# A change to a kernel

A Trainium2 kernel in raw Bass. Each change is traced through the code before it is run; then its result is given, and at the end why.

## The inputs

From the reference program:

~~~python
kernel_name = 'mk_conv_preact_d4_conv_nchw32_r4_dac04b'
~~~

The reference program's inputs, by name, type and shape:

~~~text
x: float32 [16, 32, 64, 64]
L0_conv_weight: float32 [32, 32, 3, 3]
L0_conv_bias: float32 [32]
L1_conv_weight_ih: float32 [96, 96]
L1_conv_bias_ih: float32 [96]
L1_conv_weight_hh: float32 [96, 32]
L1_conv_bias_hh: float32 [96]
L2_conv_w_real: float32 [32, 32, 16, 16]
L2_conv_w_imag: float32 [32, 32, 16, 16]
L3_conv_kernel_re: float32 [32, 32, 64, 33]
L3_conv_kernel_im: float32 [32, 32, 64, 33]
L3_conv_bias: float32 [32, 1, 1]
~~~

## The kernel

This version passes the check below. Parts that the changes do not touch are left out, as marked.

~~~python
import numpy as np
import concourse.bass as bass
from concourse import mybir
from contextlib import ExitStack
F32 = mybir.dt.float32
ALU = mybir.AluOpType
ACT = mybir.ActivationFunctionType
B, C, H, W = 16, 32, 64, 64
HM = 4
H4 = H // HM
P = HM * C
ROWS = H4 * W
KW = W // 2
NYQ = W // 2 + 1
PADK = NYQ + 1
MODES = 16
GB = 4
NG = B // GB
TILE = 2 * HM * B
XT = 2 * B
# ... lines 21 to 26 left out
def constants():
# ... lines 28 to 31 left out
    ident = np.eye(P)
# ... lines 33 to 41 left out
    row = 4 * (2 * (j // 8) + j % 2) + (j // 2) % 4
    ih = np.stack([np.stack([cos, sin], 1), np.stack([-sin, cos], 1)], 1)[:, :, :, row].reshape(P, P)
# ... lines 44 to 50 left out
    parts = dict(ident=ident, fw=fw.reshape(P, -1), fh=fh.reshape(P, -1), ih=ih, iw=iw)
    return group.astype(np.float32), {k: v.astype(np.float32) for k, v in parts.items()}
KEPT_COLS = dict(ident=P, ih=P, iw=2 * W)
FORWARD_COLS = dict(fw=4 * PADK, fh=2 * H)
def program(nc, x, conv_w, conv_b, scan_wi, scan_wh, scan_b, w2, w3, w9, out_b, group_d, const_d, out):
    ctx = ExitStack()
    with ctx:
        def sem(name):
            return ctx.enter_context(nc.semaphore(name))
        def sb(name, cols):
            return ctx.enter_context(nc.sbuf_tensor(name, [P, cols], F32))
        image = sb("image", B * ROWS)
        spec = sb("spec", 2 * H * 4 * XT)
# ... lines 64 to 68 left out
        conv_m = matrices[:, nf:nf + 5 * P]
        scan_m = matrices[:, nf + 5 * P:nf + 14 * P]
        group_m = matrices[:, nf + 14 * P:nf + 15 * P]
        small = sb("small", 560)
        psum = ctx.enter_context(nc.psum_tensor("psum", [P, 8, 512], F32))
        cm = {}
        for buf, widths in ((kept, KEPT_COLS), (forward_m, FORWARD_COLS)):
            at = 0
            for k, n in widths.items():
                cm[k] = buf[:, at:at + n]
                at += n
        at = [0]
        def sm(n):
            at[0] += n
            return small[:, at[0] - n:at[0]]
        bn = sm(32 * 6)
# ... lines 85 to 87 left out
        sq0, var0, rstd_in0, sq1, var1, rstd_in1 = [bn[:, 128 + 4 * i:132 + 4 * i] for i in range(6)]
        mv = sm(32)
        gs = sm(32)
        sq = sm(16)
        mean, rstd, shift = sm(16), sm(16), sm(16)
        energy = sm(16)
        delta = sm(16)
        primed = sm(1)
        var, rstd_in = sm(16), sm(16)
# ... lines 97 to 103 stand in the diff
        HB = B * H4 // 2
        off = 4 * H4 * PADW
        def scan_buf():
            nonlocal off
            off += HB
            return spec[:, off - HB:off]
        state = [scan_buf() for _ in range(2)]
        upper_e = spec[:, off:off + 4 * HB]
# ... lines 112 to 120 stand in the diff
        by_h = work[:, 8192:8192 + C * 4 * PADK]
        w2_m = work[:, 12544:16640]
        diag = [work[:, i * CHUNK_T * PLANES:(i + 1) * CHUNK_T * PLANES] for i in range(4)]
        w3_m = [w2_m[:, 1024 * i:1024 + 1024 * i] for i in range(4)]
        spec9 = conv_m[:, 0:16 * XT]
        squares = [diag[3][:, CHUNK * (i + 1):CHUNK * (i + 2)] for i in range(4)] \
            + [scan_m[:, CHUNK * (i % 2):CHUNK * (i % 2) + CHUNK] for i in range(4)]
        l2_copy = diag[3][:, 0:CHUNK]
        nyq = matrices[:, 0:2 * H * B]
# ... lines 130 to 135 left out
        conv_w_in, scan_w_in, group_in, const_in = map(sem, ("conv_w_in", "scan_w_in", "group_in", "const_in"))
        conv_b_in, small_in = sem("conv_b_in"), sem("small_in")
        w2_in = sem("w2_in")
        w3_in = [sem(f"w3_in{i}") for i in range(4)]
        conv_zeroed, scan_zeroed, pads_zeroed, eps_set = map(sem, ("conv_zeroed", "scan_zeroed", "pads_zeroed", "eps_set"))
        table_in = sem("table_in")
        half0, half1 = sem("half0"), sem("half1")
        carried = sem("carried")
        stat0, stat1 = sem("stat0"), sem("stat1")
        sum0, sum1 = sem("sum0"), sem("sum1")
        dev0, dev1 = sem("dev0"), sem("dev1")
# ... lines 147 to 156 stand in the diff
        reset_done = [sem(f"reset_done{h}") for h in range(2)]
        pre_ready = [sem(f"pre_ready{h}") for h in range(2)]
        keep_ready = [sem(f"keep_ready{h}") for h in range(2)]
        mix_ready = [sem(f"mix_ready{h}") for h in range(2)]
        added = [sem(f"added{h}") for h in range(2)]
        staged = [sem(f"staged{q}") for q in range(2)]
        t_done, t_act, t_dve = sem("t_done"), sem("t_act"), sem("t_dve")
        w_done, w_act, w_dve = sem("w_done"), sem("w_act"), sem("w_dve")
        h_done, h_act, h_dve = sem("h_done"), sem("h_act"), sem("h_dve")
# ... lines 166 to 193 left out
        ds = bass.ds
        def images(j, n=GB):
            return image[:, ds(j * (GB * ROWS), n * ROWS)]
        def sc0_ready(j, u):
            return steps_all(1) if j is None and u == 0 else EXTRA0 + KGN * (1 if j is None else j + 1)
        def rows_of(buf, u):
            return buf[u % 2].rearrange("p (h w) -> p h w", w=PADW)[:, :, 1:1 + W]
        def source(j, u):
            return image[:, ds(j * (GB * ROWS) + u * ROWS, ROWS)].rearrange("p (h w) -> p h w", w=W)
        def to_cols(op, j, u, cols, *func, **kw_):
            dst = columns.rearrange("p (w b h) -> p w b h", b=B, h=H4)[:, cols, ds(j * GB + u, 1), :] \
                .rearrange("p w o h -> p (o h) w")
            src = image[:, ds(j * (GB * ROWS) + u * ROWS, ROWS)].rearrange("p (h w) -> p h w", w=W)[:, :, cols]
            return op(dst, src, *func, **kw_)
        def to_stage(copy, j, q, *func, rows_=slice(0, H4)):
# ... lines 209 to 211 left out
        def by_channel(copy, dst, n, *func):
            to = dst.rearrange("p (c m e) -> p m c e", m=P, e=2)[:, 16 * n:16 * n + 16]
            return copy(to, psum[:, n, :].rearrange("p (m c e) -> p m c e", m=16, e=2), *func)
        def to_by_h(copy, k, q, ri, *func):
            banks, chans = (2, 3) if k < 5 else (1, 2)
            at_ = (2 * k + 4) % 8
            src = psum[H * q:H * q + H, at_:at_ + banks, 0:4 * PADK * chans] \
# ... lines 219 to 222 left out
        def to_spectrum(copy, j, n, *func):
            if n < 8:
                g, t = n // 4, n % 4
                src = psum[:, n, :].rearrange("p (b r k) -> p b r k", b=GB, r=2)
                dst = spec[:, :].rearrange("p (g k t r b) -> p g t b r k", g=2, k=H, t=4, r=2)
                dst = dst[:, g, t, ds(j * GB, GB)]
            else:
                src = psum[:, 0, 0:2 * 16 * GB].rearrange("p (b r k) -> p b r k", b=GB, r=2)
                dst = spec9.rearrange("p (k r b) -> p b r k", k=16, r=2)[:, ds(j * GB, GB)]
            return copy(dst, src, *func)
        rstd_bank = psum[:, 5, 256:256 + B]
        def positive(multiply, slot, m, columns_, dev):
# ... lines 235 to 237 left out
            return multiply(dst, src, scale, ALU.mult)
        def negative(activation, slot, m):
            d = diag[slot][C * m:C * m + C, :].rearrange("p (t k q b) -> p t k q b", k=3, q=HM, b=B)
            return activation(d[:, :, 0, m, :], d[:, :, 2, m, :], ACT.Copy, scale=-1.0)
        def chunk(c):
            return spec[:, ds(c * CHUNK, CHUNK)]
        def low_result(t, m, half):
            return psum[C * t:C * t + C, 2 * half:2 * half + 2, :] \
# ... lines 246 to 249 left out
        def add_low(add, t, m, half):
            res = low_copy(m, half) if t == 3 else low_result(t, m, half)
            low = spec[C * m:C * m + C, 2 * half * CHUNK:2 * (half + 1) * CHUNK] \
                .rearrange("p (k t r b) -> p k t r b", t=4, r=2, b=B)[:, :, t]
            return add(low, low, res, ALU.add)
# ... lines 255 to 257 left out
        def to_kw(copy, k, x_, ri, *func):
            src = psum[H * x_:H * x_ + H, 2 * k:2 * k + 2, :].rearrange("p n (o r h e) -> p (n o) r h e", o=4, r=2, e=2)[:, :, ri]
# ... lines 260 to 263 left out
        def _(sp):
            for u in range(GB):
                sp.dma_start(image[:, u * ROWS:(u + 1) * ROWS], x[:, u * ROWS:(u + 1) * ROWS]).then_inc(x_first[u], 16)
            sp.wait_ge(conv_w_in, 16 * 6)
            for j in range(1, NG):
                sp.dma_start(images(j), x[:, j * GB * ROWS:(j + 1) * GB * ROWS]).then_inc(x_in[j], 16)
            sp.wait_ge(scan_zeroed, 1)
            sv = scan_m[:, :].rearrange("p (k m) -> p k m", m=P)
            for hi in range(HM):
                lo, up = max(0, hi - 1), min(HM, hi + 2)
                sp.dma_start(sv[C * hi:C * hi + C, 0:3, C * lo:C * up],
                             scan_wi[:, :, C * (lo - hi + 1):C * (up - hi + 1)]).then_inc(scan_w_in, 16)
                sp.dma_start(sv[C * hi:C * hi + C, 3:5, C * hi:C * hi + C], scan_wh[:, 0:2]).then_inc(scan_w_in, 16)
                sp.dma_start(sv[C * hi:C * hi + C, 6, C * hi:C * hi + C], scan_wh[:, 2]).then_inc(scan_w_in, 16)
            sp.dma_start(sv[P - C:P, 3:6, 0:C], scan_wi[:, :, 2 * C:3 * C]).then_inc(scan_w_in, 16)
# ... lines 279 to 304 stand in the diff
            for i in range(4):
                sp.wait_ge(l2_done, i + 1)
                sp.dma_start(w3_m[i], w3[:, i * 1024:(i + 1) * 1024]).then_inc(w3_in[i], 16)
            sp.wait_ge(mix_done, 1)
            sp.dma_start(w3_m[0], w9).then_inc(w3_in[0], 16)
            with sp.Fori(1, NCHUNK // 4) as q:
                for i in range(4):
                    sp.wait_ge(mix_done, q * 4 + (i - 2))
                    slot = (i + 1) % 4
                    sp.dma_start(w3_m[slot], w3[:, ds(q * 4096 + i * 1024, 1024)]).then_inc(w3_in[slot], 16)
            with sp.Fori(0, NG - 1) as j:
                sp.wait_ge(image_done, j * 16 + 16)
                sp.dma_start(out[:, ds(j * (GB * ROWS), GB * ROWS)], images(j)).then_inc(stored, 16)
            last = (NG - 1) * GB * ROWS
            for i in range(4):
                sp.wait_ge(image_done, (NG - 1) * 16 + 4 * (i + 1))
                band = [t[:, last:last + GB * ROWS].rearrange("p (b i m) -> p b i m", b=GB, i=4)[:, :, i] for t in (out, image)]
                sp.dma_start(band[0], band[1]).then_inc(stored, 16)
            sp.wait_ge(stored, 16 * (NG + 3))
        @block.gpsimd
        def _(pool):
            pool.dma_start(group_m[:, :], group_d).then_inc(group_in, 16)
            for hm in range(HM):
                q = slice(C * hm, C * hm + C)
                pool.dma_start(bias_c[q, :], conv_b).then_inc(conv_b_in, 16)
            for hm in range(HM):
                q = slice(C * hm, C * hm + C)
                pool.dma_start(bias_o[q, :], out_b).then_inc(small_in, 16)
                pool.dma_start(bias_s[q, :], scan_b).then_inc(small_in, 16)
            nc.gpsimd.memset(scan_m[:, :], 0.0).then_inc(scan_zeroed, 1)
            def normalise_parts(j, u, first=False):
# ... lines 336 to 338 left out
                up, lo, x_ = rows_of(upper, u), rows_of(lower, u), source(j, u)
                parts = ((slice(P - C, P), up[P - C:P, 1:H4], x_[P - C:P, 0:H4 - 1]),
                         (slice(C, 2 * C), lo[C:2 * C], x_[C:2 * C]),
                         (slice(0, C), lo[0:C, 0:H4 - 1], x_[0:C, 1:H4]))
                for i, (q, to, of) in enumerate(parts):
# ... lines 344 to 346 left out
                    nc.gpsimd.tensor_scalar(to, of, sc0[q, u:u + 1], sh0[q, u:u + 1],
                                            ALU.mult, ALU.add).then_inc(norm_pool, 1)
            pool.wait_ge(scan_zeroed, 1)
# ... lines 350 to 355 left out
            def lower_edge(h, parity):
                return edges_of(h, parity)[1].rearrange("p (b h) -> p b h", h=H4)[0:C, :, 0:H4 - 1]
            def below(buf):
                return buf.rearrange("p (b h) -> p b h", h=H4)[0:C, :, 1:H4]
            def add_state(h, w):
                col = image[:, h * (B // 2 * ROWS):(h + 1) * (B // 2 * ROWS)] \
                    .rearrange("p (n w) -> p n w", w=W)[:, :, ds(w, 1)]
                nc.gpsimd.tensor_tensor(col, col, state[h].unsqueeze(2), ALU.add).then_inc(added[h], 1)
            def scan_step(h, w, parity):
                pool.wait_ge(keep_ready[h], w)
                pool.wait_ge(mix_ready[h], w)
                nc.gpsimd.tensor_tensor(lower_edge(h, parity), below(mix[h]), below(keep[h]),
                                        ALU.subtract).then_inc(lower_ready[h], 1)
                pool.wait_ge(state_ready[h], w + 1)
                add_state(h, w)
            for h in range(2):
                pool.wait_ge(state_ready[h], 1)
                nc.gpsimd.tensor_copy(lower_edge(h, 1), below(state[h])).then_inc(lower_ready[h], 1)
                add_state(h, 0)
            with pool.Fori(0, W // 2 - 1) as i:
                for k in range(2):
                    for h in range(2):
                        scan_step(h, i * 2 + (k + 1), k)
            for h in range(2):
                scan_step(h, W - 1, 0)
# ... lines 381 to 397 left out
            for half in range(2):
                pool.wait_ge(l2_moved, HM * (half + 1))
                pool.wait_ge(sq_done, 2 * half + 3)
                for i, (t, m) in enumerate(ON_POOL):
# ... lines 402 to 421 left out
            with pool.Fori(2, NG) as j:
                pool.wait_ge(a_done, j * 8)
                nc.gpsimd.tensor_copy(ystage.rearrange("p (n b) -> p n b", b=GB),
                                      spec[:, :].rearrange("p (n b) -> p n b", b=B)[:, :, ds(j * GB, GB)]
                                      ).then_inc(ystaged, 1)
        @block.tensor
        def _(pe):
            mm = nc.tensor.matmul
            cv = conv_m[:, :].rearrange("p (k m) -> p k m", m=P)
            sv = scan_m[:, :].rearrange("p (k m) -> p k m", m=P)
            def keep_warm(n, data):
                for _ in range(n):
                    mm(psum[:, 4, 0:P], data, data, start=True, stop=True)
            def sum0_of(lo, n, need):
                pe.wait_ge(stat0, need)
                mm(psum[:, 7, 2 * lo:2 * (lo + n)], group_m[:, :], mv0[:, 2 * lo:2 * (lo + n)],
                   start=True, stop=True).then_inc(sum0, 1)
            def sum1_of(lo, n, need):
                pe.wait_ge(stat1, need)
                mm(psum[:, 6, 2 * lo:2 * (lo + n)], group_m[:, :], mv1[:, 2 * lo:2 * (lo + n)],
                   start=True, stop=True).then_inc(sum1, 1)
            def conv_group(j, first, last):
                for u in range(GB):
                    if u == 1 and not first:
                        sum1_of(0, GB, (j - 1) * KGN + steps_mean(GB))
                    if u == 3 and not last:
# ... lines 448 to 451 left out
                    for half in range(2):
# ... lines 453 to 455 left out
                        for kx in range(3):
                            for i, rows_ in enumerate(both):
                                o = slice(i * (P // 2), (i + 1) * (P // 2))
                                last_mm = mm(psum[o, n % 4, :], cv[:, kx, o], rows_[:, 8 * half:8 * half + 8, kx:kx + W],
                                             start=kx == 0, stop=kx == 2)
                        last_mm.then_inc(conv_done, 1)
                    if first and u == 0:
                        sum0_of(1, GB - 1, steps_all(1) + steps_mean(GB - 1))
            pe.wait_ge(group_in, 16)
            sum0_of(0, 1, steps_mean(1))
            pe.wait_ge(pads_zeroed, 12)
            keep_warm(WARM_X, upper_e[0:96, 0:HB])
            pe.wait_ge(conv_w_in, 16 * 6)
# ... lines 469 to 523 stand in the diff
            pe.wait_ge(const_in, 32)
            pe.wait_ge(r_gate[1], W - 1)
            keep_warm(WARM_SCAN_END, cm["ident"])
            for h in range(2):
                pe.wait_ge(z_gate[h], W - 1)
                pe.wait_ge(pre_ready[h], W - 1)
            def transposes(j, first=False):
                for n in range(8):
                    if first and n % 2 == 0 and n < 4:
                        pe.wait_ge(staged[0], 1 + n // 2)
# ... lines 534 to 538 left out
                    for i in range(4):
                        h4 = 4 * (n % 4) + i
                        last = nc.tensor.transpose(psum[:, n, P * i:P * i + P], sg[:, n // 4, h4, :, :], cm["ident"])
                    last.then_inc(t_done, 1)
            def over_w(j, first):
                pe.wait_ge(t_act, j * 6 + 6)
                pe.wait_ge(t_dve, j * 2 + 2)
                for k in range(6):
# ... lines 547 to 553 left out
                    for c in range(6 * k, min(6 * k + 6, C)):
                        last = mm(psum[:, (c // 3 + 4) % 8, 4 * PADK * (c % 3):4 * PADK * (c % 3) + 4 * PADK],
                                  bw[:, :, c // 2, c % 2], cm["fw"],
                                  start=True, stop=True)
                    last.then_inc(w_done, 1)
            def over_h(j, last_group=False):
                pe.wait_ge(w_act, j * 12 + 12)
                pe.wait_ge(w_dve, j * 12 + 12)
                for n in range(8):
# ... lines 563 to 567 left out
                    for b in range(GB):
                        last = mm(psum[:, n, 2 * H * b:2 * H * b + 2 * H], bh[:, b, n % 2, 4 * (n // 2):4 * (n // 2) + 4], cm["fh"],
                                  start=True, stop=True)
                    last.then_inc(h_done, 1)
                if last_group:
                    pe.wait_ge(h_act, j * 6 + 2)
                    pe.wait_ge(stat2, B + 2)
                    mm(psum[:, 1, 0:2 * B], group_m, mv, start=True, stop=True).then_inc(sum2, 1)
                pe.wait_ge(h_act, j * 6 + 1)
                fh = cm["fh"].rearrange("p (r k) -> p r k", r=2)
                for b in range(GB):
                    for q in range(4):
                        last = mm(psum[C * q:C * q + C, 0, 32 * b:32 * b + 32], bh[:, b, 0, KW // 2],
                                  fh[:, :, 16 * q:16 * q + 16], start=True, stop=True)
                last.then_inc(h_done, 1)
# ... lines 583 to 592 left out
            def tiles(weights, planes, bank, done, starts=True):
                wt = weights.rearrange("p (t r o) -> p t r o", r=2, o=C)
                pl = planes.rearrange("p (t m) -> p t m", m=PLANES)
                for k in range(CHUNK_T // 4):
                    for r, from_, to in ((0, 64, 192), (1, 0, 128)):
                        for q in range(4):
                            o = psum[C * q:C * q + C, bank, TILE * k:TILE * k + TILE]
                            t = 4 * k + q
                            last = mm(o, wt[:, t, r, :], pl[:, t, from_:to], start=starts and k == 0 and r == 0,
                                      stop=r == 1, skip_group_check=True)
                last.then_inc(done, 1)
            def sum_squares(s_):
                pe.wait_ge(sq_done, s_ + 2 + s_ // 4)
                mm(psum[:, 6 + s_ // 4, :], group_m, squares[s_], start=s_ % 4 == 0, stop=s_ % 4 == 3
                   ).then_inc(sq_summed, 1)
            pe.wait_ge(h_act, 6 * NG - 1)
            keep_warm(WARM_OPERAND, cm["ident"])
# ... lines 610 to 618 left out
            mm(psum[:, 5, 0:B], group_m, delta, start=True, stop=True).then_inc(sum3, 1)
            for s_ in range(4, 8):
                if s_ == 6:
                    keep_warm(WARM_SQUARES, cm["ident"])
                sum_squares(s_)
            keep_warm(WARM_NORM, cm["ident"])
            def mix(s_, slot, bank, weights_in, y_needed, starts=True):
# ... lines 626 to 629 left out
                if y_needed is not None:
# ... lines 631 to 640 left out
            kh = by_kh.rearrange("p (o m e) -> p m o e", m=P, e=2)
            kwv = by_kw.rearrange("p (x h m e) -> p x h e m", x=2, m=P, e=2)
            def back_transposes(j, first):
                if first:
                    src = spec[:, :].rearrange("p (g k r q b) -> p g k r q b", g=2, k=H, r=2, q=4)
# ... lines 646 to 650 left out
                for i_, n in enumerate(T_ORDER if first else range(8)):
# ... lines 652 to 657 left out
                    for i in range(4):
                        last = nc.tensor.transpose(psum[:, n, P * i:P * i + P], src[:, g, :, :, i, b], cm["ident"])
                    last.then_inc(a_done, 1)
            def back(j, first, last_group=False):
                pe.wait_ge(a_act, j * 6 + 6)
                pe.wait_ge(a_dve, j * 2 + 2)
                for n in range(8):
                    if not first:
                        pe.wait_ge(image_done, j * 16 + (2 * n - 14))
                    for i in range(4):
                        last = mm(psum[:, n, P * i:P * i + P], kh[:, :, 2 * n + i // 2, i % 2], cm["ih"],
                                  start=True, stop=True)
                    last.then_inc(b_done, 1)
# ... lines 671 to 674 left out
                for n in range(8):
# ... lines 676 to 680 left out
                    for i in range(2):
                        for x_ in range(2):
                            at_ = 256 * i + 128 * x_
                            last = mm(psum[:, n, at_:at_ + 128], kwv[:, x_, n, i], cm["iw"], start=True, stop=True)
                    last.then_inc(c_done, 1)
# ... lines 686 to 691 left out
        def _(act):
            a = nc.scalar.activation
            def deviation(d, v_, lo, n, stat_sem, need, dev_sem):
                act.wait_ge(stat_sem, need)
                a(d[:, lo:lo + n], v_[:, lo:lo + n], ACT.Sqrt, bias=eps_c).then_inc(dev_sem, 1)
            def normalise(j, u, first=False):
# ... lines 698 to 700 left out
                up, lo, x_ = rows_of(upper, u), rows_of(lower, u), source(j, u)
                for to, of, q in ((up, x_, slice(0, P - C)), (lo, x_, slice(2 * C, P))):
                    a(to[q], of[q], ACT.Identity, scale=sc0[q, u:u + 1], bias=sh0[q, u:u + 1]).then_inc(norm_act, 1)
            def to_columns(j, images_):
                for u in images_:
                    to_cols(a, j, u, slice(0, W), ACT.Identity, scale=sc1[:, u:u + 1],
                            bias=sh1[:, u:u + 1]).then_inc(columns_ready, 1)
            def conv_group(j, first, last):
                for u in range(GB):
                    if u < GB - 1:
                        normalise(j, u + 1, first)
                    elif not last:
# ... lines 713 to 722 left out
            cv = conv_m[:, :].rearrange("p (k m) -> p k m", m=P)
            for hi in range(HM):
                lo, up = max(0, hi - 1), min(HM, hi + 2)
                act.dma_start(cv[C * hi:C * hi + C, 0:3, C * lo:C * up],
                              conv_w[:, :, C * (lo - hi + 1):C * (up - hi + 1)]).then_inc(conv_w_in, 16)
            act.dma_start(cv[P - C:P, 0:3, 0:C], conv_w[:, :, 2 * C:3 * C]).then_inc(conv_w_in, 16)
            act.dma_start(cv[0:C, 0:3, P - C:P], conv_w[:, :, 0:C]).then_inc(conv_w_in, 16)
            deviation(rstd_in0, var0, 0, 1, stat0, steps_var(1), dev0)
            act.wait_ge(pads_zeroed, 12)
            normalise(0, 0, True)
            deviation(rstd_in0, var0, 1, GB - 1, stat0, steps_all(1) + steps_var(GB - 1), dev0)
# ... lines 734 to 739 stand in the diff
            act.wait_ge(stat1, before + steps_all(GB - 1))
            to_columns(NG - 1, (0, 1))
            before += steps_all(GB - 1)
            deviation(rstd_in1, var1, GB - 1, 1, stat1, before + steps_var(1), dev1)
            to_columns(NG - 1, (2,))
            act.wait_ge(stat1, before + steps_all(1))
            to_cols(a, NG - 1, GB - 1, slice(0, W // 2), ACT.Identity, scale=sc1[:, GB - 1:GB],
                    bias=sh1[:, GB - 1:GB]).then_inc(columns_ready, 1)
            def state_edges(h, w, parity):
                act.wait_ge(state_ready[h], w + 1)
                s = state[h].rearrange("p (b h) -> p b h", h=H4)
                up = edges_of(h, parity)[0].rearrange("p (b h) -> p b h", h=H4)
# ... lines 752 to 764 stand in the diff
                candidate(0, w)
                gates(1, w)
                state_edges(0, w, 1 - parity)
                candidate(1, w)
            state_edges(0, 0, 1)
            scan_step(1, 1)
            scan_step(2, 0)
            scan_step(3, 1)
            with act.Fori(1, W // 4) as i:
                for k in range(4):
                    scan_step(i * 4 + k, k % 2)
            act.wait_ge(added[0], W)
            for i in range(2):
                to_stage(a, 0, 0, ACT.Copy, rows_=slice(8 * i, 8 * i + 8)).then_inc(staged[0], 1)
            act.wait_ge(added[1], W)
            def move_by_w(j):
                for i, n in enumerate(BY_ACT):
                    act.wait_ge(t_done, j * 8 + (n + 1))
                    by_channel(a, by_w, n, ACT.Copy).then_inc(t_act, 1)
            def forward(j, last_group=False):
                for k in range(6):
                    act.wait_ge(w_done, j * 6 + (k + 1))
                    for ri in range(2):
                        to_by_h(a, k, 0, ri, ACT.Copy).then_inc(w_act, 1)
# ... lines 789 to 792 left out
                for n in (0, 1, 2, 4, 6, 8):
                    act.wait_ge(h_done, j * 9 + (n + 1))
                    to_spectrum(a, j, n, ACT.Copy).then_inc(h_act, 1)
                    if last_group and n == 8:
                        act.wait_ge(stat2, B + 5)
                        a(rstd_in[:, 0:B], var[:, 0:B], ACT.Sqrt, bias=eps_c).then_inc(dev2, 1)
            move_by_w(0)
            act.wait_ge(t_done, 8)
            to_stage(a, 1, 1, ACT.Copy).then_inc(staged[1], 1)
# ... lines 802 to 804 left out
            def square(s_):
# ... lines 806 to 809 left out
                if s_ % 4 == 0:
                    act.wait_ge(sq_done, s_ + 1 + s_ // 4)
                    a(buf[0:C, 0:B], buf[0:C, 0:B], ACT.Copy, scale=0.5).then_inc(sq_done, 1)
# ... lines 813 to 821 left out
            for half in range(2):
                act.wait_ge(l2_done, 2 * half + 2)
                for m in range(HM):
                    a(low_copy(m, half), low_result(3, m, half), ACT.Copy).then_inc(l2_moved, 1)
# ... lines 826 to 831 left out
            a(rstd_in[:, 0:B], var[:, 0:B], ACT.Sqrt, bias=eps_c).then_inc(dev3, 1)
# ... lines 833 to 836 left out
            def move_y(c, i, need):
                act.wait_ge(mix_done, need)
                a(chunk(c), psum[:, i, :], ACT.Copy).then_inc(y_moved, 1)
            def move_nyquist(t):
                src = psum[C * t:C * t + C, 4, :].rearrange("p (k r q b) -> p r q k b", k=4, r=2, q=4)
                dst = nyq[0:C, :].rearrange("p (r q k t b) -> p r q k t b", r=2, q=4, k=4, b=B)
                for ri in range(2):
                    a(dst[:, ri, :, :, t], src[:, ri], ACT.Copy).then_inc(nyq_moved, 1)
# ... lines 845 to 865 left out
            def move_transposes(j, order):
                for i, n in enumerate(order):
                    if i in BY_ACT:
                        act.wait_ge(a_done, j * 8 + (i + 1))
                        by_channel(a, by_kh, n, ACT.Copy).then_inc(a_act, 1)
            def move_kh(j):
                for k in range(4):
                    act.wait_ge(b_done, j * 8 + (2 * k + 2))
                    for ri in range(2):
                        to_kw(a, k, 0, ri, ACT.Copy).then_inc(b_act, 1)
            yv = ystage.rearrange("p (n b) -> p n b", b=GB)
            sv_ = spec[:, :].rearrange("p (n b) -> p n b", b=B)
            move_transposes(0, T_ORDER)
            a(yv[:, 0:512], sv_[:, 0:512, GB:2 * GB], ACT.Copy).then_inc(ystaged, 1)
# ... lines 880 to 884 left out
        def _(dve):
            v = nc.vector
            def chain(norm, lo, n, base):
                half_sem, stat_sem, sum_sem, dev_sem, bnv, mv_, gs_, sq_, var_, dev_in, bank, scale, shifted = norm
                cols = slice(lo, lo + n)
# ... lines 890 to 898 left out
                def to_mean(halves):
                    dve.wait_ge(half_sem, halves)
                    step(v.memset(q, 0.0))
                    for u in range(lo, lo + n):
                        step(v.bn_aggr(mv_[:, 2 * u:2 * u + 2], bnv[:, 12 * u:12 * u + 12]))
                    settle()
                    step(v.tensor_tensor(q, m[:, :, 0], m[:, :, 0], ALU.mult))
                    settle()
                    step(v.tensor_tensor(m[:, :, 1], m[:, :, 1], q, ALU.add))
                    assert count[0] == steps_mean(n)
                def to_var(sums):
                    dve.wait_ge(sum_sem, sums)
                    step(v.tensor_copy(gs_[:, 2 * lo:2 * (lo + n)], psum[:, bank, 2 * lo:2 * (lo + n)]))
                    settle()
                    step(v.tensor_tensor(q, g[:, :, 0], g[:, :, 0], ALU.mult))
# ... lines 914 to 916 left out
                def to_scale(devs):
# ... lines 918 to 920 left out
                    step(v.scalar_tensor_tensor(out=shifted[:, cols], in0=g[:, :, 0], scalar=-1.0, in1=scale[:, cols],
                                                op0=ALU.mult, op1=ALU.mult))
# ... lines 923 to 927 left out
            def half_stats(bnv, half_sem, j, u, halves=(0, 1)):
                for k in [2 * u + half for half in halves]:
                    at_ = 6 * (k % 8)
                    v.bn_stats(bnv[:, at_:at_ + 6],
                               image[:, ds(j * (GB * ROWS) + 512 * k, 512)]).then_inc(half_sem, 1)
            def add_conv(j, u, halves=(0, 1)):
                for half in halves:
                    dve.wait_ge(conv_done, j * 8 + (2 * u + half + 1))
                    part = image[:, ds(j * (GB * ROWS) + (2 * u + half) * 512, 512)]
                    v.scalar_tensor_tensor(out=part, in0=psum[:, (2 * u + half) % 4, :], scalar=bias_c[:, 0:1],
                                           in1=part, op0=ALU.add, op1=ALU.add).then_inc(conv_added, 1)
            def conv_group(j, first, last):
                before1 = chain(norm1, 0, GB, (j - 1) * KGN) if not first else None
                next0 = chain(norm0, 0, GB, (j + 1) * KGN + EXTRA0) if not last else None
                for u in range(GB):
                    if u == GB - 1 and not last:
# ... lines 944 to 955 left out
                    if u < GB - 1 and not last:
# ... lines 957 to 962 left out
                    if u == 2 and not last:
                        next0[0](j * 8 + 16)
                    if u == GB - 1 and not last:
# ... lines 966 to 968 left out
            v.memset(conv_m[:, 0:3 * P], 0.0).then_inc(conv_zeroed, 1)
            v.memset(eps_c, EPS).then_inc(eps_set, 1)
            for i in range(2):
# ... lines 972 to 974 left out
                v.memset(upper[i][P - C:P, 1:1 + W], 0.0).then_inc(pads_zeroed, 1)
                v.memset(lower[i][0:C, (H4 - 1) * PADW + 1:H4 * PADW - 1], 0.0).then_inc(pads_zeroed, 1)
                v.memset(upper_e[96 * i:96 + 32 * i], 1.0 - i).then_inc(pads_zeroed, 1)
                v.memset(lower_e[C * i:C * i + C], float(i)).then_inc(pads_zeroed, 1)
# ... lines 979 to 987 left out
            for u in range(2, GB):
                dve.wait_ge(x_first[u], 16)
                half_stats(bn0, half0, 0, u)
            rest[0](8)
            rest[1](2)
            rest[2](2)
            dve.wait_ge(x_in[1], 16)
            conv_group(0, True, False)
            for j in range(2, NG):
# ... lines 997 to 1002 stand in the diff
            for half in range(2):
                add_conv(NG - 1, GB - 1, (half,))
                dve.wait_ge(conv_added, 2 * B - 1 + half)
                half_stats(bn1, half1, NG - 1, GB - 1, (half,))
            three[1](NG)
            dve.wait_ge(columns_ready, B - GB)
            three[2](NG)
            one[0](8 * NG)
            one[1](NG + 1)
# ... lines 1012 to 1027 stand in the diff
                dve.wait_ge(z_gate[h], w)
                dve.wait_ge(lower_ready[h], w)
                v.scalar_tensor_tensor(out=keep[h], in0=gz[h], scalar=1.0, in1=columns[:, ds(w * (2 * HB) + h * HB, HB)],
                                       op0=ALU.subtract, op1=ALU.mult).then_inc(keep_ready[h], 1)
                dve.wait_ge(n_gate[h], w)
                v.tensor_tensor(mix[h], gn[h], gz[h], ALU.mult).then_inc(mix_ready[h], 1)
                dve.wait_ge(mix_ready[h], w)
                dve.wait_ge(keep_ready[h], w)
                dve.wait_ge(added[h], w)
                dve.wait_ge(sedge_ready[h], w)
                v.tensor_tensor(state[h], mix[h], keep[h], ALU.subtract).then_inc(state_ready[h], 1)
# ... lines 1039 to 1053 left out
            def mean_of_all():
# ... lines 1055 to 1058 left out
                step2(v.tensor_tensor(sq, m16[:, :, 0], m16[:, :, 0], ALU.mult))
                settle2()
                step2(v.tensor_tensor(m16[:, :, 1], m16[:, :, 1], sq, ALU.add))
                assert n2[0] == B + 2
            def variance_of_all():
                dve.wait_ge(sum2, 1)
                step2(v.tensor_copy(gs, psum[:, 1, 0:2 * B]))
                settle2()
                step2(v.tensor_tensor(sq, g16[:, :, 0], g16[:, :, 0], ALU.mult))
# ... lines 1068 to 1074 left out
            def forward(j, last_group=False):
# ... lines 1076 to 1081 left out
                for k in range(8):
                    v.bn_stats(bn[:, ds(j * 48 + 6 * k, 6)],
                               image[:, ds(j * (GB * ROWS) + 512 * k, 512)]).then_inc(half2, 1)
# ... lines 1085 to 1100 left out
            step2(v.tensor_scalar(shift, g16[:, :, 0], float(H * W), None, ALU.mult))
# ... lines 1102 to 1104 left out
            dc = spec[0:C, 0:B]
# ... lines 1106 to 1115 left out
            res = psum[:, 0:4, :].rearrange("p n (k r q b) -> p (n k) r q b", k=4, r=2, q=4)
            col0 = spec[0:C, 0:H * 4 * XT].rearrange("p (k t r b) -> p k t r b", t=4, r=2, b=B)[:, :, 0]
            o = res[0:C, :, :, 0, :]
            for half_ in range(2):
                dve.wait_ge(l2_done, 2 * half_ + 2)
                dve.wait_ge(sq_done, 2 * half_ + 3)
                if half_ == 0:
                    v.scalar_tensor_tensor(out=sq[0:C, :], in0=o[:, 0, 0, :], scalar=1.0, in1=shift[0:C, :],
                                           op0=ALU.mult, op1=ALU.add).then_inc(l2_added, 1)
                    dve.wait_ge(l2_added, 2)
                    v.tensor_tensor(dc, dc, sq[0:C, :], ALU.add).then_inc(l2_added, 1)
                    dve.wait_ge(l2_added, 3)
                    v.tensor_copy(delta[0:C, :], dc).then_inc(stat3, 1)
                lo, hi = (1, 8) if half_ == 0 else (8, MODES)
                for sign, ri, dst in ((0.5, 0, col0[:, lo:hi, 0, :]), (0.5, 1, col0[:, lo:hi, 1, :]),
                                      (0.5, 0, col0[:, H - lo:H - hi:-1, 0, :]),
                                      (-0.5, 1, col0[:, H - lo:H - hi:-1, 1, :])):
                    v.scalar_tensor_tensor(out=dst, in0=o[:, lo:hi, ri, :], scalar=sign, in1=dst,
                                           op0=ALU.mult, op1=ALU.add).then_inc(l2_added, 1)
# ... lines 1135 to 1145 left out
            step3(v.tensor_reduce(energy, psum[:, 6, :].rearrange("p (n b) -> p b n", b=B),
                                  mybir.AxisListType.X, ALU.add))
            dve.wait_ge(sum3, 1)
            step3(v.tensor_scalar(mean, psum[:, 5, 0:B], 8.0 / (2 * H * W), None, ALU.mult))
            settle3()
            step3(v.scalar_tensor_tensor(out=energy, in0=energy, scalar=-ENERGY, in1=var, op0=ALU.mult, op1=ALU.add))
            step3(v.tensor_tensor(sq, mean, mean, ALU.mult))
# ... lines 1153 to 1156 left out
            step3(v.tensor_reduce(sq, psum[:, 7, :].rearrange("p (n b) -> p b n", b=B),
                                  mybir.AxisListType.X, ALU.add))
            settle3()
            step3(v.scalar_tensor_tensor(out=var, in0=sq, scalar=ENERGY, in1=energy, op0=ALU.mult, op1=ALU.add))
            assert n3[0] == STAT3 - 3
            step3(v.scalar_tensor_tensor(out=dc, in0=mean[0:C, :], scalar=-float(H * W), in1=dc,
                                         op0=ALU.mult, op1=ALU.add))
# ... lines 1164 to 1167 left out
            def positives(s_, slot, columns_, need):
                if need is not None:
# ... lines 1170 to 1175 left out
            def symmetrise(ri, half_b, before):
                part = slice(half_b * (B // 2), (half_b + 1) * (B // 2))
                y0 = spec[0:C, 0:H * 4 * XT].rearrange("p (k r q b) -> p k r q b", r=2, q=4, b=B)[:, :, ri, 0, part]
                n32 = nyq[0:C, :].rearrange("p (r k b) -> p r k b", r=2, b=B)[:, 1 - ri, :, part]
                ts = t_sum[0:C, :].rearrange("p (k b) -> p k b", b=B // 2)
                back_ = slice(H - 1, 0, -1)
                mirror = ALU.add if ri == 0 else ALU.subtract
# ... lines 1183 to 1185 left out
                v.tensor_tensor(ts, ts, n32, ALU.subtract if ri == 0 else ALU.add).then_inc(sym, 1)
                dve.wait_ge(sym, before + 3)
                v.tensor_tensor(y0[:, 1:H], ts[:, 1:H], n32[:, back_], ALU.add).then_inc(sym, 1)
                v.tensor_tensor(y0[:, 0:1], ts[:, 0:1], n32[:, 0:1], ALU.add).then_inc(sym, 1)
# ... lines 1190 to 1202 left out
            def move_transposes(j, order):
                for i, n in enumerate(order):
# ... lines 1205 to 1212 left out
            def add_result(j):
                for n in range(8):
                    dve.wait_ge(c_done, j * 8 + (n + 1))
                    for i in range(2):
                        part = images(j).rearrange("p (b h w) -> p h b w", b=GB, w=W)[:, 2 * n + i]
                        res = psum[:, n, 256 * i:256 * i + 256].rearrange("p (b w) -> p b w", b=GB)
                        v.scalar_tensor_tensor(out=part, in0=res, scalar=bias_o[:, 0:1], in1=part,
                                               op0=ALU.add, op1=ALU.add).then_inc(image_done, 1)
            yv = ystage.rearrange("p (n b) -> p n b", b=GB)
            sv_ = spec[:, :].rearrange("p (n b) -> p n b", b=B)
# ... lines 1223 to 1231 left out
def kernel(x, L0_conv_weight, L0_conv_bias, L1_conv_weight_ih, L1_conv_bias_ih, L1_conv_weight_hh,
# ... lines 1233 to 1235 left out
    def rows(a, n=P):
# ... lines 1237 to 1255 left out
    args.append(nc.dram_tensor("out_dram", [P, B * ROWS], F32, kind="ExternalOutput").ap())
# ... lines 1257 to 1260 left out
~~~

## The check

Each version is built for the chip and then run in the instruction-level simulator with its race detector on. The run must end, and the outputs must be finite and agree with the reference within bounds. A version can fail by a data race, a semaphore race, a deadlock, NaN or inf, wrong values, a read of memory that it has not written, or a refusal by the build. The simulator fills memory that was never written with NaN and refuses most reads of bytes that still belong to an earlier tile.

## Change 1, to the kernel above

~~~diff
--- before.py
+++ after.py
@@ -97,7 +97,6 @@
         sc0, sh0, sc1, sh1 = sm(GB), sm(GB), sm(GB), sm(GB)
         bias_c, bias_o, eps_c = sm(1), sm(1), sm(1)
         bias_s = sm(6)
-        bias_rz = sm(2)
         PADW = W + 2
         upper = [spec[:, i * H4 * PADW:(i + 1) * H4 * PADW] for i in range(2)]
         lower = [spec[:, (2 + i) * H4 * PADW:(3 + i) * H4 * PADW] for i in range(2)]
@@ -112,9 +111,10 @@
         lower_e = spec[:, off + 4 * HB:off + 8 * HB]
         off += 8 * HB
         def edges_of(h, parity):
-            at_ = (2 * h + parity) * HB
+            at_ = (2 * parity + h) * HB
             return upper_e[:, at_:at_ + HB], lower_e[:, at_:at_ + HB]
         gr, gz, gn, pre1, pre2, keep, mix = [[scan_buf() for _ in range(2)] for _ in range(7)]
+        bias_z = spec[:, off:off + 4 * C]
         columns = work[:, 0:B * ROWS]
         stage = work[:, 0:4096]
         by_w = work[:, 4096:8192]
@@ -147,10 +147,12 @@
         norm_act, norm_pool = sem("norm_act"), sem("norm_pool")
         conv_done, conv_added = sem("conv_done"), sem("conv_added")
         columns_ready, last_columns = sem("columns_ready"), sem("last_columns")
-        bias_ready = sem("bias_ready")
-        cur_in = [[sem(f"cur_in{h}{parity}") for parity in range(2)] for h in range(2)]
+        bias_spread, bias_turned, bias_written = map(sem, ("bias_spread", "bias_turned", "bias_written"))
+        cur_first = [sem(f"cur_first{h}") for h in range(2)]
+        cur_in = [sem(f"cur_in{parity}") for parity in range(2)]
         state_ready = [sem(f"state_ready{h}") for h in range(2)]
         sedge_ready = [sem(f"sedge_ready{h}") for h in range(2)]
+        h_sum = [sem(f"h_sum{h}") for h in range(2)]
         lower_ready = [sem(f"lower_ready{h}") for h in range(2)]
         r_sum, z_sum, n_sum = [[sem(f"{g}_sum{h}") for h in range(2)] for g in "rzn"]
         r_gate, z_gate, n_gate = [[sem(f"{g}_gate{h}") for h in range(2)] for g in "rzn"]
@@ -279,26 +281,30 @@
             sp.dma_start(sv[0:C, 3:6, P - C:P], scan_wi[:, :, 0:C]).then_inc(scan_w_in, 16)
             sp.dma_start(kept[:, :], const_d[:, 0:sum(KEPT_COLS.values())]).then_inc(const_in, 16)
             sp.dma_start(forward_m, const_d[:, sum(KEPT_COLS.values()):]).then_inc(const_in, 16)
-            def current(h, w, parity):
-                up, lo = edges_of(h, parity)
-                for to, q in ((up, slice(0, P // 2)), (lo, slice(P // 2, P))):
-                    sp.dma_start(to[q], columns[q, ds(w * (2 * HB) + h * HB, HB)]).then_inc(cur_in[h][parity], 16)
+            SIDES = ((upper_e, slice(0, P // 2)), (lower_e, slice(P // 2, P)))
+            def first_current(h):
+                for e, q in SIDES:
+                    sp.dma_start(e[q, 2 * HB + h * HB:2 * HB + (h + 1) * HB],
+                                 columns[q, 2 * HB + h * HB:2 * HB + (h + 1) * HB]).then_inc(cur_first[h], 16)
+            def current(w, parity):
+                for e, q in SIDES:
+                    sp.dma_start(e[q, parity * 2 * HB:(parity + 1) * 2 * HB],
+                                 columns[q, ds(w * (2 * HB), 2 * HB)]).then_inc(cur_in[parity], 16)
             sp.wait_ge(pads_zeroed, 12)
             sp.wait_ge(columns_ready, B // 2)
-            current(0, 1, 1)
-            current(0, 2, 0)
+            first_current(0)
             sp.wait_ge(columns_ready, B)
             sp.wait_ge(last_columns, 1)
-            current(1, 1, 1)
-            current(1, 2, 0)
+            first_current(1)
+            current(2, 0)
             with sp.Fori(0, (W - 4) // 2) as i:
                 for k in range(2):
                     for h in range(2):
                         sp.wait_ge(z_sum[h], i * 2 + (k + 1))
-                        current(h, i * 2 + (k + 3), (k + 1) % 2)
+                    current(i * 2 + (k + 3), (k + 1) % 2)
             for h in range(2):
                 sp.wait_ge(z_sum[h], W - 3)
-                current(h, W - 1, 1)
+            current(W - 1, 1)
             sp.wait_ge(state_ready[0], W)
             sp.wait_ge(state_ready[1], W)
             sp.dma_start(w2_m, w2).then_inc(w2_in, 16)
@@ -469,55 +475,55 @@
             conv_group(0, True, False)
             with pe.Fori(1, NG - 1) as j:
                 conv_group(j, False, False)
+            pe.wait_ge(const_in, 32)
+            pe.wait_ge(bias_spread, 4)
+            for g in range(4):
+                for row in (C, 2 * C):
+                    last = mm(psum[row:row + C, 5, P * g:P * g + P], bias_z[:, C * g:C * g + C], cm["ident"],
+                              start=True, stop=True)
+            last.then_inc(bias_turned, 1)
             conv_group(NG - 1, False, True)
             sum1_of(0, GB - 1, (NG - 1) * KGN + steps_mean(GB - 1))
             keep_warm(WARM_CONV_NORM, group_m)
             sum1_of(GB - 1, 1, (NG - 1) * KGN + steps_all(GB - 1) + steps_mean(1))
             keep_warm(WARM_CONV_NORM, group_m)
-            def from_column(h, w):
-                mm(psum[:, 4 * h + 3, 0:HB], sv[:, 6, :], columns[:, ds(w * (2 * HB) + h * HB, HB)],
-                   start=True, stop=True)
-            def banks_free(h, w):
-                pe.wait_ge(reset_done[h], w - 1)
-            def from_state(h, w, parity, nth):
-                pe.wait_ge(state_ready[h], w)
-                for g in (0, 2, 1):
-                    mm(psum[:, 4 * h + g, 0:HB], sv[:, g, :], state[h], start=True, stop=False)
-                pe.wait_ge(cur_in[h][parity], nth * 32)
+            HALVES = [slice(i * (P // 2), (i + 1) * (P // 2)) for i in range(2)]
+            def from_state(h, w, g):
+                if g == 0:
+                    pe.wait_ge(state_ready[h], w)
+                for o in HALVES:
+                    mm(psum[o, 4 * h + g, 0:HB], sv[:, g, o], state[h], start=True, stop=False)
+            def from_edges(h, g, parity, starts=False):
+                for o, e in zip(HALVES, edges_of(h, parity)):
+                    last = mm(psum[o, 4 * h + g, 0:HB], sv[:, 3 + g, o], e, start=starts, stop=True)
+                return last
+            def half_step(h, w, parity, nth):
+                from_state(h, w, 0)
+                from_state(h, w, 2)
+                if nth is None:
+                    pe.wait_ge(cur_first[h], 32)
+                else:
+                    pe.wait_ge(cur_in[parity], nth * 32)
                 pe.wait_ge(sedge_ready[h], w)
                 pe.wait_ge(lower_ready[h], w)
-                for g, s in ((0, r_sum), (2, n_sum), (1, z_sum)):
-                    for i, e in enumerate(edges_of(h, parity)):
-                        o = slice(i * (P // 2), (i + 1) * (P // 2))
-                        last = mm(psum[o, 4 * h + g, 0:HB], sv[:, 3 + g, o], e, start=False, stop=True)
-                    last.then_inc(s[h], 1)
+                from_edges(h, 0, parity).then_inc(r_sum[h], 1)
+                from_edges(h, 3, parity, True).then_inc(h_sum[h], 1)
+                from_edges(h, 2, parity).then_inc(n_sum[h], 1)
+                from_state(h, w, 1)
+                from_edges(h, 1, parity).then_inc(z_sum[h], 1)
             pe.wait_ge(scan_w_in, 16 * 14)
-            pe.wait_ge(columns_ready, B // 2)
+            pe.wait_ge(bias_written, 2)
             pe.wait_ge(conv_added, 2 * B)
-            from_column(0, 1)
-            from_state(0, 1, 1, 1)
-            pe.wait_ge(columns_ready, B)
-            pe.wait_ge(last_columns, 1)
+            half_step(0, 1, 1, None)
             pe.wait_ge(stat1, (NG - 1) * KGN + steps_all(GB - 1) + steps_all(1))
-            from_column(1, 1)
-            from_state(1, 1, 1, 1)
-            banks_free(0, 2)
-            from_column(0, 2)
-            def scan_step(w, parity, nth):
-                from_state(0, w, parity, nth)
-                banks_free(1, w)
-                from_column(1, w)
-                from_state(1, w, parity, nth)
-                banks_free(0, w + 1)
-                from_column(0, w + 1)
+            half_step(1, 1, 1, None)
             with pe.Fori(0, (W - 4) // 4) as i:
                 for k in range(4):
-                    scan_step(i * 4 + (k + 2), k % 2, i * 2 + (1 + (k + 1) // 2))
-            scan_step(W - 2, 0, W // 2 - 1)
-            from_state(0, W - 1, 1, W // 2)
-            banks_free(1, W - 1)
-            from_column(1, W - 1)
-            from_state(1, W - 1, 1, W // 2)
+                    for h in range(2):
+                        half_step(h, i * 4 + (k + 2), k % 2, i * 2 + (k // 2 + 1))
+            for w in (W - 2, W - 1):
+                for h in range(2):
+                    half_step(h, w, w % 2, w // 2)
             bw = by_w.rearrange("p (c m e) -> p m c e", m=P, e=2)
             bh = by_h.rearrange("p (b k c e) -> p b e k c", b=GB, c=C, e=2)
             sg = stage.rearrange("p (q h b w) -> p q h b w", q=2, b=2, w=W)
@@ -734,6 +740,12 @@
             conv_group(0, True, False)
             with act.Fori(1, NG - 1) as j:
                 conv_group(j, False, False)
+            act.wait_ge(scan_zeroed, 1)
+            act.wait_ge(bias_turned, 1)
+            sv = scan_m[:, :].rearrange("p (k m) -> p k m", m=P)
+            turned = psum[:, 5, 0:4 * P].rearrange("p (k m) -> p k m", m=P)
+            for row, o in ((C, slice(P // 2, P)), (2 * C, slice(0, P // 2))):
+                a(sv[row:row + C, 3:7, o], turned[row:row + C, :, o], ACT.Copy).then_inc(bias_written, 1)
             conv_group(NG - 1, False, True)
             before = (NG - 1) * KGN
             deviation(rstd_in1, var1, 0, GB - 1, stat1, before + steps_var(GB - 1), dev1)
@@ -752,13 +764,12 @@
                 a(up[P - C:P, :, 1:H4], s[P - C:P, :, 0:H4 - 1], ACT.Copy).then_inc(sedge_ready[h], 1)
             def gates(h, w):
                 act.wait_ge(r_sum[h], w)
-                a(gr[h], psum[:, 4 * h, 0:HB], ACT.Sigmoid, bias=bias_rz[:, 0:1]).then_inc(r_gate[h], 1)
+                a(gr[h], psum[:, 4 * h, 0:HB], ACT.Sigmoid).then_inc(r_gate[h], 1)
                 act.wait_ge(z_sum[h], w)
-                a(gz[h], psum[:, 4 * h + 1, 0:HB], ACT.Sigmoid, bias=bias_rz[:, 1:2]).then_inc(z_gate[h], 1)
+                a(gz[h], psum[:, 4 * h + 1, 0:HB], ACT.Sigmoid).then_inc(z_gate[h], 1)
             def candidate(h, w):
                 act.wait_ge(pre_ready[h], w)
-                a(gn[h], pre2[h], ACT.Tanh, bias=bias_s[:, 2:3]).then_inc(n_gate[h], 1)
-            act.wait_ge(bias_ready, 1)
+                a(gn[h], pre2[h], ACT.Tanh).then_inc(n_gate[h], 1)
             def scan_step(w, parity):
                 gates(0, w)
                 state_edges(1, w - 1, parity)
@@ -997,6 +1008,12 @@
                 dve.wait_ge(x_in[j], 16)
             with dve.Fori(1, NG - 1) as j:
                 conv_group(j, False, False)
+            dve.wait_ge(small_in, 16 * 8)
+            v.memset(bias_z, 0.0).then_inc(bias_spread, 1)
+            dve.wait_ge(bias_spread, 1)
+            v.tensor_copy(bias_z[:, 0:3 * C:C + 1], bias_s[:, 0:3]).then_inc(bias_spread, 1)
+            v.tensor_copy(bias_z[:, 3:3 + C + 2:C + 1], bias_s[:, 3:5]).then_inc(bias_spread, 1)
+            v.tensor_copy(bias_z[:, 3 * C + 5:3 * C + 6], bias_s[:, 5:6]).then_inc(bias_spread, 1)
             conv_group(NG - 1, False, True)
             three, one = chain(norm1, 0, GB - 1, (NG - 1) * KGN), chain(norm1, GB - 1, 1, (NG - 1) * KGN + steps_all(GB - 1))
             three[0](8 * NG - 2)
@@ -1012,16 +1029,14 @@
             one[2](NG + 1)
             to_cols(v.tensor_scalar, NG - 1, GB - 1, slice(W // 2, W), sc1[:, GB - 1:GB], sh1[:, GB - 1:GB],
                     ALU.mult, ALU.add).then_inc(last_columns, 1)
-            dve.wait_ge(small_in, 16 * 8)
-            v.tensor_tensor(bias_rz, bias_s[:, 0:2], bias_s[:, 3:5], ALU.add).then_inc(bias_ready, 1)
             for h in range(2):
                 if h == 1:
                     dve.wait_ge(columns_ready, B)
                 v.tensor_copy(state[h], columns[:, h * HB:h * HB + HB]).then_inc(state_ready[h], 1)
             def new_state(h, w):
+                dve.wait_ge(h_sum[h], w)
                 dve.wait_ge(r_gate[h], w)
-                v.scalar_tensor_tensor(out=pre1[h], in0=psum[:, 4 * h + 3, 0:HB], scalar=bias_s[:, 5:6], in1=gr[h],
-                                       op0=ALU.add, op1=ALU.mult).then_inc(reset_done[h], 1)
+                v.tensor_tensor(pre1[h], gr[h], psum[:, 4 * h + 3, 0:HB], ALU.mult).then_inc(reset_done[h], 1)
                 dve.wait_ge(n_sum[h], w)
                 dve.wait_ge(reset_done[h], w)
                 v.tensor_tensor(pre2[h], pre1[h], psum[:, 4 * h + 2, 0:HB], ALU.add).then_inc(pre_ready[h], 1)
~~~

### Trace

1. Diff, in order:
- `bias_rz` (2 columns of `small`) goes.
- `edges_of` becomes parity-major.
- `bias_z` takes 128 columns of `spec` after the scan buffers.
- Semaphores: `bias_ready` and four `cur_in` go; three bias semaphores, `cur_first[2]`, `cur_in[2]` and `h_sum[2]` arrive.
- SP: one DMA pair now loads both halves of a column.
- PE: transposes `bias_z` into bank 5. The scan drops `from_column`/`banks_free`, splits state products by `HALVES`, and forms bank 4h+3 from edges with `sv` slot 6.
- ACT: copies bank 5 into `sv` slots 3 to 6; gates and candidate lose their bias.
- DVE: fills `bias_z`; `pre1` becomes a product.

2. Space. `off` starts at 4·16·66 = 4224. State takes 256, edges 1024, fourteen buffers 1792, giving 7296. `bias_z` ends at 7424, inside `spec` of 2·64·4·32 = 16384. The padded images stop at 4224, so the printed conv code touches none of it. Five semaphores leave and nine come, a small growth.

3. `bias_z` contents. `0:96:33` names 0, 33, 66, so `bias_s` 0, 1, 2 land in blocks 0, 1, 2. `3:37:33` names 3 and 36, so `bias_s` 3 and 4 land in blocks 0 and 1. Column 101 puts `bias_s` 5 in block 3. Lengths 3, 2 and 1 match the sources. The memset is waited through `bias_spread` 1 before the copies, the copies name disjoint elements, and `small_in` at 128 covers Pool's eight DMAs. PE's wait for 4 needs all four increments.

4. Transpose. `psum[row + r, 5, 128g + m]` = `bias_z[m, 32g + r]`. Output partitions start at 32 and 64, 32 rows each; four blocks of 128 columns fill exactly one 2 KiB bank. `ident` is covered by `const_in` 32. Each product has start and stop both set, so cleared bits harm nothing. The increment is on the last matmul; the Trainium skill's TensorE page says matmuls complete in program order, so one increment covers all eight.

5. Does bank 5 collide? Conv uses banks 0 to 3, `keep_warm` 4, sums 6 and 7. ACT reads 5 after `bias_turned`; PE next writes 5 in `half_step(1, ...)`, after `bias_written` 2. Closed.

6. Do ACT's writes hit DMA bytes in `sv`? ACT writes rows 32:64 with columns 64:128, and rows 64:96 with columns 0:64, slots 3 to 6. SP writes hidden weights on diagonal blocks, and corner blocks in rows 96:128 and 0:32. They are disjoint. The memset is ordered by `scan_zeroed`, and PE waits for both `bias_written` and `scan_w_in` 224. Slots 0 to 2 are untouched.

7. Are there ones facing those rows? The memset of `upper_e[0:96]` is 1.0, and current data covers only rows 0:64, so rows 64:96 stay one. `lower_e[32:64]` is 1.0; rows 0:32 are the edge and 64:128 current data. Output half 0 uses the upper buffer, half 1 the lower. Summing 32 rows yields b0+b3 for r, b1+b4 for z, b2 for n, b5 for hidden n. Slot 6 is zero in corner rows, so edges add nothing there. The algebra equals the removed biases: `pre1` was (hidden + b5)·r and b2 was added inside tanh.

8. Could the new PE waits deadlock? DVE reaches the fill after groups 1 and 2. Their sums come from PE's same group (`sum1_of` for j−1 at u=1, the next sum at u=3), and PE has issued all of group 2 before waiting. ACT then waits on PE's bank 5 work, which needs only DVE and the constants. Those constants are DMAs SP issues without waiting on PE. No cycle in the printed lines.

9. Edge layout. Parity 1 lies at 256 + 128h. `first_current` copies column 1 at 256 + 128h to that place. `current` fills columns 0:256 or 256:512 with column w, both h. Other `edges_of` users keep calling the function, so they follow the new layout.

10. Counts. Column 2 gives `cur_in[0]` = 32. Loop i=0 loads 3 into parity 1 (32) and 4 into parity 0 (64); i=29 loads 61 and 62; the tail loads 63. PE: w=2 and w=3 ask nth 1; w=4 and 5 ask 2; i=14 ends at w=61 with nth 30; w=62 and 63 ask 31. Parity 0 has columns 2..62, 31 loads, and parity 1 has 3..63, 31 loads. w=1 takes `cur_first[h]` 32 from two DMAs.

11. Can increments of two loads mix, or a load overwrite live data? Column 4 issues only after both `z_sum` reach 2. z is the last group of `half_step`, and PE passed `cur_in[0]` 32 before it, so the preceding load had landed and its readers were done. Column 3 follows both `z_sum` 1, after both first loads were consumed. The tail's 61 matches parity 1's last use. SP's wait for h=1 cannot block h=0 at w=3, because PE issues h=1 at w=1 earlier.

12. Removed `banks_free`. Bank 4h+3 was read by DVE for `pre1` at w−1. `half_step` begins with `state_ready[h]` ≥ w, which follows `pre1`, `pre2`, `n_gate` and `mix` of w−1. Hence every bank of h is free. Late `from_state(h, w, 1)` reads `state[h]`, which DVE overwrites only after `z_gate` w, which needs `z_sum` w. DVE's new `h_sum` wait covers bank 4h+3; r, hidden, n and z sit in different banks, so reading one while PE writes the next is not a bank conflict.

13. Accumulation. `start=True` on partitions 0:64 and 64:128 clears separate quadrants; the edge products then add. The hidden pair starts and stops on its own bank. Each group covers 128 columns of its bank with no second open group. `pre1` reads one PSUM input and one SBUF input, legal for DVE.

14. Removed `columns_ready` and `last_columns` waits on PE. PE no longer reads `columns`. DVE waits `columns_ready` B before the steps. Its own writes of columns 32 to 63 reach later reads through SP's `last_columns` wait, `cur_in`, PE and `z_gate`. Conv banks are guarded by `conv_added` 32, banks 6 and 7 by the `stat1` wait before h=1.

15. Balance. The riskiest new access is the shared `current` DMA that overwrites both halves of a parity; `sp.wait_ge(z_sum[h], i * 2 + (k + 1))` over both h closes it. The next, bank 5 reuse, is closed by `pe.wait_ge(bias_written, 2)`. Left-out lines hold parts of the conv groups, a small residual. The forecast is that the version passes.

Verdict before the run: it passes the check (chance of passing: 88 in 100).

### Result

The version passed the check. It also gave the right result on a Trainium2 chip.

## Why change 1 passed

A near version failed with a data race:

~~~text
PsumBankConflict: PSUM bank conflict (core 0): DVE READ(psum) and the earlier PE WRITE(psum) both use PSUM bank 3, partitions 0-31, and nothing orders them: the earlier instruction is PE instruction #239 and engine DVE is only synchronized with PE instructions through #238.
Prior Instruction I-889 :  PE Matmult out=[dt.float32@psum_set+1536:[[4096, 64], [1, 128]]] in=[dt.float32@spec_set+4736:[[16384, 128], [1, 128]], dt.float32@matrices_set+1672:[[2560, 128], [1, 64]]] start_tensor_calc=True stop_tensor_calc=True tile_size=(128, 64) tile_position=(0, 0) 
[cut]
~~~

From that version to this one:

~~~diff
--- before.py
+++ after.py
@@ -153,4 +153,5 @@
         state_ready = [sem(f"state_ready{h}") for h in range(2)]
         sedge_ready = [sem(f"sedge_ready{h}") for h in range(2)]
+        h_sum = [sem(f"h_sum{h}") for h in range(2)]
         lower_ready = [sem(f"lower_ready{h}") for h in range(2)]
         r_sum, z_sum, n_sum = [[sem(f"{g}_sum{h}") for h in range(2)] for g in "rzn"]
@@ -507,5 +508,5 @@
                 pe.wait_ge(lower_ready[h], w)
                 from_edges(h, 0, parity).then_inc(r_sum[h], 1)
-                from_edges(h, 3, parity, True)
+                from_edges(h, 3, parity, True).then_inc(h_sum[h], 1)
                 from_edges(h, 2, parity).then_inc(n_sum[h], 1)
                 from_state(h, w, 1)
@@ -1034,4 +1035,5 @@
                 v.tensor_copy(state[h], columns[:, h * HB:h * HB + HB]).then_inc(state_ready[h], 1)
             def new_state(h, w):
+                dve.wait_ge(h_sum[h], w)
                 dve.wait_ge(r_gate[h], w)
                 v.tensor_tensor(pre1[h], gr[h], psum[:, 4 * h + 3, 0:HB], ALU.mult).then_inc(reset_done[h], 1)
~~~

The easiest place to break is the hidden sum in bank 4h+3. In the old kernel `from_column` was issued before the group that raised `r_sum`. DVE's `dve.wait_ge(r_gate[h], w)` therefore covered it, since the Trainium skill's TensorE page says matmuls complete in program order. The change issues `from_edges(h, 3, parity, True)` after the r product. ACT can then make `r_gate` while PE is still writing the hidden sum, and `n_sum` is waited on only after `pre1`. `.then_inc(h_sum[h], 1)` with `dve.wait_ge(h_sum[h], w)` supplies the missing order.

The near version lacks exactly those lines. Its message has a DVE read of bank 3 against PE instruction #239, with DVE synchronized only through #238. The printed matmul starts at 1536 = 3·512 in PSUM and reads `spec` at 4736 = 4480 + 256, which is the upper edge at h = 0, parity 1. Its output covers 64 partitions and its tile position is (0, 0), so it is the first half of the hidden product. #238 is likely the last r matmul. The rule comes from the message, and the skill's PSUM page agrees: two engines on one bank and quadrant must be ordered.

The trace in hindsight. The forecast was right. Step 12 decided it, with "DVE's new `h_sum` wait covers bank 4h+3", though it does not say that `r_gate` no longer covers that bank, and step 15 ranks other accesses as riskiest. Step 7 is false in "Slot 6 is zero in corner rows": SP writes `scan_wh[:, 2]` into slot 6 at rows 0:32, columns 0:32 and at rows 96:128, columns 96:128. The blocks facing the edges are zero: rows 96:128 with columns 0:64, and rows 0:32 with columns 64:128. The conclusion survives. The load counts recount correctly: 31 per parity, last `nth` 31. Step 8 leans on partly left-out conv groups; the clean run settles its deadlock doubt and the bias algebra of steps 3 to 7.

To carry over. When a matmul is moved behind the one whose semaphore its reader relied on, check that the reader waits on an increment at or after the moved matmul before it touches that PSUM bank.
